# Start-up of the gated graph kernel: split weight loads, eight-bank weight products, and preparation of layers 1 and 2, the second graph's mask and `wh_lo` deferred or moved to another engine

A Trainium2 kernel in raw Bass, reviewed for correctness before it was run.

## The reference

~~~python
import numpy as np
import jax
import jax.numpy as jnp
def _softmax(x, axis=-1):
    return jax.nn.softmax(x, axis=axis)
def _gelu(x):
    return jax.nn.gelu(x, approximate=True)
def _silu(x):
    return jax.nn.silu(x)
def _sigmoid(x):
    return jax.nn.sigmoid(x)
def _layernorm(x, axis=-1, eps=1e-5):
    m = jnp.mean(x, axis=axis, keepdims=True)
    v = jnp.var(x, axis=axis, keepdims=True)
    return (x - m) / jnp.sqrt(v + eps)
def _scatter_add(tgt, idx, src, axis=0):
    return tgt.at[idx].add(src)
def _segment_sum(src, seg, n):
    return jax.ops.segment_sum(src, seg, n)
kernel_name = 'mk_adj_preln_d1_adj_256_2d266e'
def setup_inputs(seed: int = 0):
    np.random.seed(seed)
    _w = jnp.asarray
    def _rec_inputs():
        import jax
        import jax.numpy as jnp
        _gk = jax.random.key(seed)
        x = -0.0002928 + 1 * jax.random.normal(jax.random.fold_in(_gk, 1), (32, 512, 256), jnp.float32)
        _w = (1.0 + jnp.arange(512, dtype=jnp.float32)) ** -0.5
        _w = _w / _w.mean()
        _pij = jnp.clip(0.0078125 * _w[:, None] * _w[None, :], 0.0, 1.0)
        _a = jax.random.uniform(jax.random.fold_in(_gk, 2), (32, 512, 512)) < _pij
        adj = _a.astype(jnp.int32)
        return x, adj
    x, adj = _rec_inputs()
    def _L0_gnn_setup():
        import jax, jax.numpy as jnp
        import numpy as np
        OUT = 256
        NUM_LAYERS = 3
        def _gru_cell(inp, h, w_ih, w_hh, b_ih, b_hh):
            gi = inp @ w_ih.T + b_ih
            gh = h @ w_hh.T + b_hh
            i_r, i_z, i_n = jnp.split(gi, 3, axis=-1)
            h_r, h_z, h_n = jnp.split(gh, 3, axis=-1)
            r = jax.nn.sigmoid(i_r + h_r)
            z = jax.nn.sigmoid(i_z + h_z)
            n = jnp.tanh(i_n + r * h_n)
            return (1.0 - z) * n + z * h
        key = jax.random.key(seed)
        ks = jax.random.split(key, 8)
        B, N, D = (32, 512, 256)
        x = jax.random.normal(ks[0], (B, N, D), dtype=jnp.float32)
        adj = jax.random.randint(ks[1], (B, N, N), 0, 2, dtype=jnp.int32)
        s = 1.0 / np.sqrt(OUT)
        weight = jax.random.uniform(ks[2], (NUM_LAYERS, OUT, OUT), jnp.float32, -s, s)
        w_ih = jax.random.uniform(ks[3], (3 * OUT, OUT), jnp.float32, -s, s)
        w_hh = jax.random.uniform(ks[4], (3 * OUT, OUT), jnp.float32, -s, s)
        b_ih = jax.random.uniform(ks[5], (3 * OUT,), jnp.float32, -s, s)
        b_hh = jax.random.uniform(ks[6], (3 * OUT,), jnp.float32, -s, s)
        return {'x': x, 'adj': adj, 'weight': weight, 'w_ih': w_ih, 'w_hh': w_hh, 'b_ih': b_ih, 'b_hh': b_hh}
    _L0_gnn_all = _L0_gnn_setup()
    _L0_gnn_in = {k: v for k, v in _L0_gnn_all.items() if k in ('weight', 'w_ih', 'w_hh', 'b_ih', 'b_hh', )}
    del _L0_gnn_all
    return {
        "x": x,
        "adj": adj,
        "L0_gnn_weight": _L0_gnn_in["weight"],
        "L0_gnn_w_ih": _L0_gnn_in["w_ih"],
        "L0_gnn_w_hh": _L0_gnn_in["w_hh"],
        "L0_gnn_b_ih": _L0_gnn_in["b_ih"],
        "L0_gnn_b_hh": _L0_gnn_in["b_hh"],
    }
def reference(x, adj, L0_gnn_weight, L0_gnn_w_ih, L0_gnn_w_hh, L0_gnn_b_ih, L0_gnn_b_hh):
    import jax
    import jax.numpy as jnp
    def _L0_gnn_ref(x, adj, weight, w_ih, w_hh, b_ih, b_hh):
        import jax, jax.numpy as jnp
        import numpy as np
        OUT = 256
        NUM_LAYERS = 3
        def _gru_cell(inp, h, w_ih, w_hh, b_ih, b_hh):
            gi = inp @ w_ih.T + b_ih
            gh = h @ w_hh.T + b_hh
            i_r, i_z, i_n = jnp.split(gi, 3, axis=-1)
            h_r, h_z, h_n = jnp.split(gh, 3, axis=-1)
            r = jax.nn.sigmoid(i_r + h_r)
            z = jax.nn.sigmoid(i_z + h_z)
            n = jnp.tanh(i_n + r * h_n)
            return (1.0 - z) * n + z * h
        A = (adj != 0).astype(x.dtype)
        h = x
        L = weight.shape[0]
        for i in range(L):
            m = jnp.einsum('bnd,de->bne', h, weight[i])
            aggr = jnp.einsum('bst,bsd->btd', A, m)
            h = _gru_cell(aggr, h, w_ih, w_hh, b_ih, b_hh)
        return h
    h = jnp.maximum(_layernorm(x, axis=-1), 0.0)
    x = x + _L0_gnn_ref(h, adj, L0_gnn_weight, L0_gnn_w_ih, L0_gnn_w_hh, L0_gnn_b_ih, L0_gnn_b_hh)
    return x
_drawn_inputs = setup_inputs
def setup_inputs(seed=0):
    import zlib
    import numpy as np
    out = dict(_drawn_inputs(seed))
    spreads = {}
    factors = {'L0_gnn_b_hh': 3.304}
    for name, (base, spread) in spreads.items():
        noise = np.random.default_rng([zlib.crc32(name.encode()), seed]).standard_normal(out[name].shape)
        drawn = base * np.exp(spread * noise) if base else spread * noise
        out[name] = jnp.asarray(drawn.astype(out[name].dtype))
    for name, factor in factors.items():
        out[name] = (out[name] * factor).astype(out[name].dtype)
    return out
~~~

## The kernel before

This version passed the check below.

~~~python
from contextlib import ExitStack
import concourse.bass as bass
from concourse import mybir
F32 = mybir.dt.float32
F16 = mybir.dt.float16
I32 = mybir.dt.int32
ALU = mybir.AluOpType
ACT = mybir.ActivationFunctionType
AX = mybir.AxisListType
P = 128
H_SCALE = 2.0 ** 11
AGG_SCALE = 2.0 ** 2
LN_EPS = 1e-5
POW2_BITS = 0x7F800000
def gnn_kernel(nc, x, adj, w_t, wih_t, whh_t, bih, bhh, out):
    B, N, D = x.shape
    LAYERS = w_t.shape[0]
    GATES = wih_t.shape[1]
    SC = N // P
    DC = D // P
    GC = GATES // P
    PAIRS = B // 2
    ITEMS = 2 * LAYERS
    SPLITS = ITEMS - 2
    WCOLS = GATES // 2
    WPRODS = LAYERS * DC * 2
    ctx = ExitStack()
    with ctx:
        def sb(name, shape, dt):
            return ctx.enter_context(nc.sbuf_tensor(name, shape, dt))
        def bank(name, shape, dt):
            return ctx.enter_context(nc.psum_tensor(name, shape, dt))
        def sem(name):
            return ctx.enter_context(nc.semaphore(name))
        w_sb = sb("w_sb", [P, LAYERS, DC, D], F32)
        wih_sb = sb("wih_sb", [P, DC, GATES], F32)
        whh_sb = sb("whh_sb", [P, DC, GATES], F32)
        wx_hi = sb("wx_hi", [P, LAYERS, DC, GATES], F16)
        wx_lo = sb("wx_lo", [P, LAYERS, DC, GATES], F16)
        wh_hi = sb("wh_hi", [P, DC, GATES], F16)
        wh_lo = sb("wh_lo", [P, DC, GATES], F16)
        bih_sb = sb("bih_sb", [P, GC], F32)
        bhh_sb = sb("bhh_sb", [P, GC], F32)
        bsum = sb("bsum", [P, GC], F32)
        bhn = sb("bhn", [P, DC], F32)
        ident_h = sb("ident_h", [P, P], F16)
        ident_f = sb("ident_f", [P, P], F32)
        minus_half = sb("minus_half", [P, SC], F32)
        wmax = sb("wmax", [P, 3], F32)
        wmax_all = sb("wmax_all", [P, 3], F32)
        bound = sb("bound", [P, 2], F32)
        pow2 = sb("pow2", [P, 1], F32)
        rpow2 = sb("rpow2", [P, 1], F32)
        gate_unscale = sb("gate_unscale", [P, 1], F32)
        gate_scale = sb("gate_scale", [P, 1], F32)
        wx_scale = sb("wx_scale", [P, 1], F32)
        wh_scale = sb("wh_scale", [P, 1], F32)
        adj_in = [sb(f"adj_in{m}", [P, SC, N], I32) for m in range(2)]
        mask = [sb(f"mask{m}", [P, SC, N], F16) for m in range(2)]
        x_in = [sb(f"x_in{m}", [P, SC, D], F32) for m in range(2)]
        x_out = [sb(f"x_out{m}", [P, SC, D], F32) for m in range(2)]
        nat_hi = [sb(f"nat_hi{m}", [P, SC, D], F16) for m in range(2)]
        nat_lo = [sb(f"nat_lo{m}", [P, SC, D], F16) for m in range(2)]
        hT_hi = [[sb(f"hT_hi{m}_{s}", [P, DC, N], F16) for s in range(2)] for m in range(2)]
        hT_lo = [[sb(f"hT_lo{m}_{s}", [P, DC, N], F16) for s in range(2)] for m in range(2)]
        hT = [sb(f"hT{m}", [P, DC, N], F32) for m in range(2)]
        ln_st = [sb(f"ln_st{m}", [P, SC, 6], F32) for m in range(2)]
        ln_mv = [sb(f"ln_mv{m}", [P, SC, 2], F32) for m in range(2)]
        ln_ve = [sb(f"ln_ve{m}", [P, SC], F32) for m in range(2)]
        ln_rstd = [sb(f"ln_rstd{m}", [P, SC], F32) for m in range(2)]
        ln_rs = [sb(f"ln_rs{m}", [P, SC], F32) for m in range(2)]
        ln_y = [sb(f"ln_y{m}", [P, SC, D], F32) for m in range(2)]
        agg_hi = sb("agg_hi", [P, DC, N], F16)
        agg_lo = sb("agg_lo", [P, DC, N], F16)
        r_sb = sb("r_sb", [P, DC, N], F32)
        z_sb = sb("z_sb", [P, DC, N], F32)
        n_sb = sb("n_sb", [P, DC, N], F32)
        pre_sb = sb("pre_sb", [P, DC, N], F32)
        dif_sb = sb("dif_sb", [P, DC, N], F32)
        agg_ps = [bank(f"agg_ps{j}", [P, N], F32) for j in range(DC)]
        r_ps = bank("r_ps", [P, N], F32)
        z_ps = bank("z_ps", [P, N], F32)
        in_ps = bank("in_ps", [P, N], F32)
        hn_ps = bank("hn_ps", [P, N], F32)
        turn_ps = [bank(f"turn_ps{i}", [P, 512], F32) for i in range(2)]
        turn_h = [t[:, :].bitcast(F16) for t in turn_ps]
        prod_ps = [r_ps, z_ps, in_ps, hn_ps]
        w_loaded = sem("w_loaded")
        whh_loaded = sem("whh_loaded")
        b_loaded = sem("b_loaded")
        consts_cleared = sem("consts_cleared")
        consts_ready = sem("consts_ready")
        wmax_ready = sem("wmax_ready")
        wmax_all_ready = sem("wmax_all_ready")
        scale_step = sem("scale_step")
        scales_ready = sem("scales_ready")
        biases_ready = sem("biases_ready")
        prod_ready = sem("prod_ready")
        prod_hi_ready = sem("prod_hi_ready")
        prod_lo_ready = sem("prod_lo_ready")
        wh_hi_ready = sem("wh_hi_ready")
        wh_lo_ready = sem("wh_lo_ready")
        x_loaded = [sem(f"x_loaded{m}") for m in range(2)]
        adj_loaded = [sem(f"adj_loaded{m}") for m in range(2)]
        stored = [sem(f"stored{m}") for m in range(2)]
        x_copied = sem("x_copied")
        mask_ready = sem("mask_ready")
        ln_stats = sem("ln_stats")
        ln_aggr = sem("ln_aggr")
        ln_eps_added = sem("ln_eps_added")
        ln_rstd_ready = sem("ln_rstd_ready")
        ln_rs_ready = sem("ln_rs_ready")
        ln_centered = sem("ln_centered")
        ln_hi_ready = sem("ln_hi_ready")
        ln_lo_ready = sem("ln_lo_ready")
        h0_summed = sem("h0_summed")
        out_turned = sem("out_turned")
        out_added = sem("out_added")
        turned_hi = sem("turned_hi")
        turned_lo = sem("turned_lo")
        turned_hi_copied = sem("turned_hi_copied")
        turned_lo_copied = sem("turned_lo_copied")
        agg_ready = sem("agg_ready")
        r_ready = sem("r_ready")
        z_ready = sem("z_ready")
        in_ready = sem("in_ready")
        hn_ready = sem("hn_ready")
        agg_hi_ready = sem("agg_hi_ready")
        agg_lo_ready = sem("agg_lo_ready")
        r_sig = sem("r_sig")
        z_sig = sem("z_sig")
        n_tanh = sem("n_tanh")
        gated = sem("gated")
        pre_ready = sem("pre_ready")
        dif_ready = sem("dif_ready")
        zdif_ready = sem("zdif_ready")
        h_new = sem("h_new")
        h_hi_ready = sem("h_hi_ready")
        h_lo_ready = sem("h_lo_ready")
        def graphs(p, m):
            return 2 * p + (m + 1)
        def loads(p):
            return 16 * p + 16
        def items(p, q):
            return ITEMS * p + (q + 1)
        def halves(p, q, j):
            return DC * ITEMS * p + (DC * q + j + 1)
        def splits(p, q, j):
            return DC * SPLITS * p + (DC * q + j + 1)
        block = ctx.enter_context(nc.Block())
        @block.sync
        def _(sp):
            def graph(t, p, m):
                return t[bass.ds(2 * p + m, 1)].rearrange("b (c p) f -> (b p) c f", p=P)
            def load_adj(p, m):
                sp.dma_start(adj_in[m][:, :, :], graph(adj, p, m)).then_inc(adj_loaded[m], 16)
            def load_x(p, m):
                sp.dma_start(x_in[m][:, :, :], graph(x, p, m)).then_inc(x_loaded[m], 16)
            def store(p, m):
                sp.wait_ge(out_added, 2 * graphs(p, m))
                sp.dma_start(graph(out, p, m), x_out[m][:, :, :]).then_inc(stored[m], 16)
            def pair(p, first=False, last=False):
                if not last:
                    for m in range(2):
                        sp.wait_ge(mask_ready, graphs(p, m))
                        load_adj(p + 1, m)
                if not first:
                    for m in range(2):
                        store(p - 1, m)
                if not last:
                    for m in range(2):
                        sp.wait_ge(x_copied, graphs(p, m))
                        load_x(p + 1, m)
            sp.dma_start(w_sb[:, :, :, :], w_t.rearrange("l (c p) d -> p l c d", p=P)).then_inc(w_loaded, 16)
            sp.dma_start(wih_sb[:, :, :], wih_t.rearrange("(c p) g -> p c g", p=P)).then_inc(w_loaded, 16)
            load_x(0, 0)
            sp.dma_start(whh_sb[:, :, :], whh_t.rearrange("(c p) g -> p c g", p=P)).then_inc(whh_loaded, 16)
            load_adj(0, 0)
            sp.dma_start(bih_sb[:, :], bih).then_inc(b_loaded, 16)
            sp.dma_start(bhh_sb[:, :], bhh).then_inc(b_loaded, 16)
            load_x(0, 1)
            load_adj(0, 1)
            pair(0, first=True)
            with sp.Fori(1, PAIRS - 1) as p:
                pair(p)
            pair(PAIRS - 1, last=True)
            for m in range(2):
                store(PAIRS - 1, m)
            for m in range(2):
                sp.wait_ge(stored[m], loads(PAIRS - 1))
        @block.gpsimd
        def _(pool):
            pool.memset(ident_h[:, :], 0.0).then_inc(consts_cleared, 1)
            pool.memset(ident_f[:, :], 0.0).then_inc(consts_cleared, 1)
            pool.memset(minus_half[:, :], -0.5).then_inc(consts_cleared, 1)
            pool.wait_ge(consts_cleared, 3)
            for t in (ident_h, ident_f):
                pool.affine_select(out=t[:, :], in_=t[:, :], compare_op=ALU.not_equal, fill=1.0, base=0,
                                   pattern=[[-1, P]], channel_multiplier=1).then_inc(consts_ready, 1)
            def rstd(p, m):
                pool.wait_ge(ln_eps_added, graphs(p, m))
                pool.tensor_tensor(ln_rstd[m][:, :], ln_ve[m][:, :], minus_half[:, :],
                                   ALU.pow).then_inc(ln_rstd_ready, 1)
            rstd(0, 0)
            pool.wait_ge(wmax_ready, 3)
            pool.partition_all_reduce(wmax_all[:, :], wmax[:, :], P,
                                      bass.bass_isa.ReduceOp.max).then_inc(wmax_all_ready, 1)
            rstd(0, 1)
            rstd(1, 0)
            rstd(1, 1)
            with pool.Fori(1, PAIRS - 1) as p:
                for m in range(2):
                    rstd(p + 1, m)
        @block.scalar
        def _(act):
            def ln_hi(m):
                act.activation(nat_hi[m][:, :, :], ln_y[m][:, :, :], ACT.Relu).then_inc(ln_hi_ready, 1)
            def copy_turned_hi(l, m):
                dst = hT_hi[m][0] if l == 0 else nat_hi[m]
                act.activation(dst[:, :, :].rearrange("p a b -> p (a b)"), turn_h[0],
                               ACT.Copy).then_inc(turned_hi_copied, 1)
            def copy_x(p, m, first):
                act.wait_ge(x_loaded[m], loads(p))
                if not first:
                    act.wait_ge(stored[m], loads(p - 1))
                act.activation(x_out[m][:, :, :], x_in[m][:, :, :], ACT.Copy).then_inc(x_copied, 1)
            def gates(p, q, j):
                l, m = q // 2, q % 2
                act.wait_ge(r_ready, halves(p, q, j))
                act.activation(r_sb[:, j, :], r_ps[:, :], ACT.Sigmoid, bias=bsum[:, j:j + 1],
                               scale=gate_unscale[:, 0:1]).then_inc(r_sig, 1)
                act.wait_ge(pre_ready, halves(p, q, j))
                act.activation(n_sb[:, j, :], pre_sb[:, j, :], ACT.Tanh, bias=bih_sb[:, 2 * DC + j:2 * DC + j + 1],
                               scale=gate_unscale[:, 0:1]).then_inc(n_tanh, 1)
                act.wait_ge(z_ready, halves(p, q, j))
                act.activation(z_sb[:, j, :], z_ps[:, :], ACT.Sigmoid, bias=bsum[:, DC + j:DC + j + 1],
                               scale=gate_unscale[:, 0:1]).then_inc(z_sig, 1)
                if l < LAYERS - 1:
                    act.wait_ge(h_new, halves(p, q, j))
                    act.activation(hT_hi[m][(l + 1) % 2][:, j, :], hT[m][:, j, :], ACT.Copy,
                                   scale=H_SCALE).then_inc(h_hi_ready, 1)
            def item(p, q, first, last):
                m = q % 2
                for j in range(DC):
                    act.wait_ge(agg_ready, halves(p, q, j))
                    act.activation(agg_hi[:, j, :], agg_ps[j][:, :], ACT.Copy,
                                   scale=AGG_SCALE / H_SCALE).then_inc(agg_hi_ready, 1)
                if 2 <= q < 4:
                    copy_x(p, m, first)
                gates(p, q, 0)
                if q < ITEMS - 1 or not last:
                    act.wait_ge(turned_hi, items(p, q + 1))
                    copy_turned_hi((q + 1) % ITEMS // 2, (q + 1) % 2)
                gates(p, q, 1)
                if q >= ITEMS - 2 and not last:
                    act.wait_ge(ln_centered, graphs(p + 1, m))
                    ln_hi(m)
            def pair(p, first=False, last=False):
                for q in range(ITEMS):
                    item(p, q, first, last)
            for m in range(2):
                act.wait_ge(ln_centered, graphs(0, m))
                ln_hi(m)
                if m == 0:
                    act.wait_ge(scales_ready, 4)
                    act.wait_ge(whh_loaded, 16)
                    act.activation(wh_hi[:, :, :], whh_sb[:, :, :], ACT.Copy,
                                   scale=wh_scale[:, 0:1]).then_inc(wh_hi_ready, 1)
                    for n in range(WPRODS):
                        l, c, g = n // (2 * DC), n // 2 % DC, n % 2
                        act.wait_ge(prod_ready, n + 1)
                        act.activation(wx_hi[:, l, c, g * WCOLS:(g + 1) * WCOLS], prod_ps[n % 4][:, 0:WCOLS],
                                       ACT.Copy, scale=wx_scale[:, 0:1]).then_inc(prod_hi_ready, 1)
                    act.wait_ge(turned_hi, 1)
                    copy_turned_hi(0, 0)
                    act.wait_ge(biases_ready, 2)
            pair(0, first=True)
            with act.Fori(1, PAIRS - 1) as p:
                pair(p)
            pair(PAIRS - 1, last=True)
        @block.vector
        def _(dve):
            def ln_statistics(m):
                for c in range(SC):
                    dve.bn_stats(ln_st[m][:, c, :], x_in[m][:, c, :]).then_inc(ln_stats, 1)
            def ln_mean_var(m):
                for c in range(SC):
                    dve.bn_aggr(ln_mv[m][:, c, :], ln_st[m][:, c, :]).then_inc(ln_aggr, 1)
            def ln_eps(m):
                dve.tensor_scalar(ln_ve[m][:, :], ln_mv[m][:, :, 1], LN_EPS, None, ALU.add).then_inc(ln_eps_added, 1)
            def ln_scale(m):
                dve.tensor_scalar(ln_rs[m][:, :], ln_rstd[m][:, :], H_SCALE, None, ALU.mult).then_inc(ln_rs_ready, 1)
            def ln_center(m):
                for c in range(SC):
                    last = dve.tensor_scalar(ln_y[m][:, c, :], x_in[m][:, c, :], ln_mv[m][:, c, 0:1],
                                             ln_rs[m][:, c:c + 1], ALU.subtract, ALU.mult)
                last.then_inc(ln_centered, 1)
            def ln_lo(m):
                dve.scalar_tensor_tensor(out=nat_lo[m][:, :, :], in0=ln_y[m][:, :, :], scalar=0.0,
                                         in1=nat_hi[m][:, :, :], op0=ALU.max, op1=ALU.subtract).then_inc(ln_lo_ready, 1)
            def make_mask(m):
                dve.tensor_scalar(mask[m][:, :, :], adj_in[m][:, :, :], 0.0, None,
                                  ALU.not_equal).then_inc(mask_ready, 1)
            def copy_turned_lo(p, q):
                l, m = q % ITEMS // 2, q % 2
                dst = hT_lo[m][0] if l == 0 else nat_lo[m]
                dve.wait_ge(turned_lo, items(p, q))
                dve.tensor_copy(dst[:, :, :].rearrange("p a b -> p (a b)"), turn_h[1]).then_inc(turned_lo_copied, 1)
            def sum_h0(p, m):
                dve.wait_ge(turned_hi_copied, items(p, m))
                dve.wait_ge(turned_lo_copied, items(p, m))
                dve.tensor_tensor(hT[m][:, :, :], hT_hi[m][0][:, :, :], hT_lo[m][0][:, :, :],
                                  ALU.add).then_inc(h0_summed, 1)
            def add_out(p, m):
                for i in range(2):
                    dve.wait_ge(out_turned, 2 * graphs(p, m) + (i - 1))
                    part = x_out[m][:, i * SC // 2:(i + 1) * SC // 2, :].rearrange("p c f -> p (c f)")
                    dve.tensor_tensor(part, turn_ps[i][:, :], part, ALU.add).then_inc(out_added, 1)
            def pre_n(p, q, j):
                dve.wait_ge(r_sig, halves(p, q, j))
                dve.wait_ge(hn_ready, halves(p, q, j))
                dve.scalar_tensor_tensor(out=pre_sb[:, j, :], in0=hn_ps[:, :], scalar=bhn[:, j:j + 1],
                                         in1=r_sb[:, j, :], op0=ALU.add, op1=ALU.mult).then_inc(gated, 1)
                dve.wait_ge(in_ready, halves(p, q, j))
                dve.wait_ge(gated, halves(p, q, j))
                dve.tensor_tensor(pre_sb[:, j, :], in_ps[:, :], pre_sb[:, j, :], ALU.add).then_inc(pre_ready, 1)
            def update(p, q, j):
                l, m = q // 2, q % 2
                dve.wait_ge(n_tanh, halves(p, q, j))
                if l == 0:
                    dve.wait_ge(h0_summed, graphs(p, m))
                    dve.scalar_tensor_tensor(out=dif_sb[:, j, :], in0=hT[m][:, j, :], scalar=1.0 / H_SCALE,
                                             in1=n_sb[:, j, :], op0=ALU.mult, op1=ALU.subtract).then_inc(dif_ready, 1)
                else:
                    dve.tensor_tensor(dif_sb[:, j, :], hT[m][:, j, :], n_sb[:, j, :],
                                      ALU.subtract).then_inc(dif_ready, 1)
                dve.wait_ge(z_sig, halves(p, q, j))
                dve.wait_ge(dif_ready, halves(p, q, j))
                dve.tensor_tensor(dif_sb[:, j, :], z_sb[:, j, :], dif_sb[:, j, :], ALU.mult).then_inc(zdif_ready, 1)
                dve.wait_ge(zdif_ready, halves(p, q, j))
                dve.tensor_tensor(hT[m][:, j, :], n_sb[:, j, :], dif_sb[:, j, :], ALU.add).then_inc(h_new, 1)
            def update_lo(p, q, j):
                l, m = q // 2, q % 2
                dve.wait_ge(h_hi_ready, splits(p, q, j))
                dve.scalar_tensor_tensor(out=hT_lo[m][(l + 1) % 2][:, j, :], in0=hT[m][:, j, :], scalar=H_SCALE,
                                         in1=hT_hi[m][(l + 1) % 2][:, j, :], op0=ALU.mult,
                                         op1=ALU.subtract).then_inc(h_lo_ready, 1)
            def item(p, q, first, last):
                l, m = q // 2, q % 2
                ahead = q >= ITEMS - 2 and not last
                for j in range(DC):
                    dve.wait_ge(agg_hi_ready, halves(p, q, j))
                    dve.scalar_tensor_tensor(out=agg_lo[:, j, :], in0=agg_ps[j][:, :], scalar=AGG_SCALE / H_SCALE,
                                             in1=agg_hi[:, j, :], op0=ALU.mult,
                                             op1=ALU.subtract).then_inc(agg_lo_ready, 1)
                if q < 2 and not first:
                    add_out(p - 1, m)
                if l == 0:
                    sum_h0(p, m)
                if ahead:
                    dve.wait_ge(x_loaded[m], loads(p + 1))
                    ln_statistics(m)
                pre_n(p, q, 0)
                if ahead:
                    dve.wait_ge(ln_stats, SC * graphs(p + 1, m))
                update(p, q, 0)
                if l < LAYERS - 1:
                    update_lo(p, q, 0)
                if ahead:
                    ln_mean_var(m)
                if q < ITEMS - 1 or not last:
                    copy_turned_lo(p, q + 1)
                if ahead:
                    dve.wait_ge(ln_aggr, SC * graphs(p + 1, m))
                    ln_eps(m)
                    dve.wait_ge(adj_loaded[m], loads(p + 1))
                    make_mask(m)
                    dve.wait_ge(ln_rstd_ready, graphs(p + 1, m))
                    ln_scale(m)
                pre_n(p, q, 1)
                if ahead:
                    dve.wait_ge(ln_rs_ready, graphs(p + 1, m))
                    ln_center(m)
                update(p, q, 1)
                if l < LAYERS - 1:
                    update_lo(p, q, 1)
                if ahead:
                    dve.wait_ge(ln_hi_ready, graphs(p + 1, m))
                    ln_lo(m)
            def pair(p, first=False, last=False):
                for q in range(ITEMS):
                    item(p, q, first, last)
            def first_ln(m):
                dve.wait_ge(x_loaded[m], 16)
                ln_statistics(m)
                dve.wait_ge(ln_stats, SC * (m + 1))
                ln_mean_var(m)
                dve.wait_ge(ln_aggr, SC * (m + 1))
                ln_eps(m)
            dve.wait_ge(w_loaded, 32)
            dve.tensor_reduce(wmax[:, 0:1], w_sb[:, :, :, :].rearrange("p a b c -> p (a b c)"), AX.X, ALU.max,
                              apply_absolute_value=True).then_inc(wmax_ready, 1)
            dve.tensor_reduce(wmax[:, 1:2], wih_sb[:, :, :].rearrange("p a b -> p (a b)"), AX.X, ALU.max,
                              apply_absolute_value=True).then_inc(wmax_ready, 1)
            first_ln(0)
            dve.wait_ge(whh_loaded, 16)
            dve.tensor_reduce(wmax[:, 2:3], whh_sb[:, :, :].rearrange("p a b -> p (a b)"), AX.X, ALU.max,
                              apply_absolute_value=True).then_inc(wmax_ready, 1)
            dve.wait_ge(ln_rstd_ready, 1)
            ln_scale(0)
            dve.wait_ge(ln_rs_ready, 1)
            ln_center(0)
            dve.wait_ge(wmax_all_ready, 1)
            dve.scalar_tensor_tensor(out=bound[:, 0:1], in0=wmax_all[:, 0:1], scalar=D / AGG_SCALE,
                                     in1=wmax_all[:, 1:2], op0=ALU.mult, op1=ALU.mult).then_inc(scale_step, 1)
            dve.wait_ge(scale_step, 1)
            dve.scalar_tensor_tensor(out=bound[:, 1:2], in0=wmax_all[:, 2:3], scalar=1.0 / H_SCALE,
                                     in1=bound[:, 0:1], op0=ALU.mult, op1=ALU.max).then_inc(scale_step, 1)
            dve.wait_ge(scale_step, 2)
            dve.tensor_scalar(bound[:, 0:1], bound[:, 1:2], 1e-30, None, ALU.max).then_inc(scale_step, 1)
            dve.wait_ge(scale_step, 3)
            dve.tensor_scalar(pow2[:, :].bitcast(I32), bound[:, 0:1].bitcast(I32), POW2_BITS, None,
                              ALU.bitwise_and).then_inc(scale_step, 1)
            dve.wait_ge(scale_step, 4)
            dve.reciprocal(rpow2[:, :], pow2[:, :]).then_inc(scale_step, 1)
            dve.wait_ge(scale_step, 5)
            dve.tensor_scalar(wx_scale[:, :], rpow2[:, :], 2.0 ** 14 / AGG_SCALE, None,
                              ALU.mult).then_inc(scales_ready, 1)
            dve.tensor_scalar(wh_scale[:, :], rpow2[:, :], 2.0 ** 14 / H_SCALE, None,
                              ALU.mult).then_inc(scales_ready, 1)
            dve.tensor_scalar(gate_scale[:, :], rpow2[:, :], 2.0 ** 14, None, ALU.mult).then_inc(scales_ready, 1)
            dve.tensor_scalar(gate_unscale[:, :], pow2[:, :], 2.0 ** -14, None, ALU.mult).then_inc(scales_ready, 1)
            dve.wait_ge(b_loaded, 32)
            dve.tensor_tensor(bsum[:, :], bih_sb[:, :], bhh_sb[:, :], ALU.add).then_inc(biases_ready, 1)
            dve.wait_ge(scales_ready, 4)
            dve.tensor_scalar(bhn[:, :], bhh_sb[:, 2 * DC:3 * DC], gate_scale[:, 0:1], None,
                              ALU.mult).then_inc(biases_ready, 1)
            dve.wait_ge(ln_hi_ready, 1)
            ln_lo(0)
            dve.wait_ge(adj_loaded[0], 16)
            make_mask(0)
            dve.wait_ge(wh_hi_ready, 1)
            dve.scalar_tensor_tensor(out=wh_lo[:, :, :], in0=whh_sb[:, :, :], scalar=wh_scale[:, 0:1],
                                     in1=wh_hi[:, :, :], op0=ALU.mult, op1=ALU.subtract).then_inc(wh_lo_ready, 1)
            for n in range(WPRODS):
                l, c, g = n // (2 * DC), n // 2 % DC, n % 2
                dve.wait_ge(prod_hi_ready, n + 1)
                dve.scalar_tensor_tensor(out=wx_lo[:, l, c, g * WCOLS:(g + 1) * WCOLS],
                                         in0=prod_ps[n % 4][:, 0:WCOLS], scalar=wx_scale[:, 0:1],
                                         in1=wx_hi[:, l, c, g * WCOLS:(g + 1) * WCOLS], op0=ALU.mult,
                                         op1=ALU.subtract).then_inc(prod_lo_ready, 1)
            copy_turned_lo(0, 0)
            first_ln(1)
            dve.wait_ge(adj_loaded[1], 16)
            make_mask(1)
            dve.wait_ge(ln_rstd_ready, 2)
            ln_scale(1)
            dve.wait_ge(ln_rs_ready, 2)
            ln_center(1)
            dve.wait_ge(ln_hi_ready, 2)
            ln_lo(1)
            dve.wait_ge(biases_ready, 2)
            pair(0, first=True)
            with dve.Fori(1, PAIRS - 1) as p:
                pair(p)
            pair(PAIRS - 1, last=True)
            for m in range(2):
                add_out(PAIRS - 1, m)
        @block.tensor
        def _(pe):
            def turn(p, q):
                l, m = q % ITEMS // 2, q % 2
                for i, (nat, tr, done) in enumerate(((nat_hi[m], hT_hi[m][l % 2], turned_hi),
                                                     (nat_lo[m], hT_lo[m][l % 2], turned_lo))):
                    for c in range(SC):
                        for d in range(DC):
                            if l == 0:
                                at, src = d * N + c * P, nat[:, c, d * P:(d + 1) * P]
                            else:
                                at, src = c * D + d * P, tr[:, d, c * P:(c + 1) * P]
                            last = pe.transpose(turn_h[i][:, at:at + P], src, ident_h[:, :])
                    last.then_inc(done, 1)
            def turn_out(m):
                for i in range(2):
                    for c in range(SC // 2):
                        for d in range(DC):
                            at = c * D + d * P
                            t0 = (i * SC // 2 + c) * P
                            last = pe.transpose(turn_ps[i][:, at:at + P], hT[m][:, d, t0:t0 + P], ident_f[:, :])
                    last.then_inc(out_turned, 1)
            def hidden(dst, l, m, g, stop):
                hi, lo = hT_hi[m][l % 2], hT_lo[m][l % 2]
                cols = slice(g * P, (g + 1) * P)
                for d in range(DC):
                    pe.matmul(dst[:, :], wh_hi[:, d, cols], hi[:, d, :], start=d == 0, stop=False)
                    pe.matmul(dst[:, :], wh_hi[:, d, cols], lo[:, d, :], start=False, stop=False)
                    last = pe.matmul(dst[:, :], wh_lo[:, d, cols], hi[:, d, :], start=False,
                                     stop=stop and d == DC - 1)
                return last
            def incoming(dst, l, g, start):
                cols = slice(g * P, (g + 1) * P)
                for d in range(DC):
                    pe.matmul(dst[:, :], wx_hi[:, l, d, cols], agg_hi[:, d, :], start=start and d == 0, stop=False)
                    pe.matmul(dst[:, :], wx_lo[:, l, d, cols], agg_hi[:, d, :], start=False, stop=False)
                    last = pe.matmul(dst[:, :], wx_hi[:, l, d, cols], agg_lo[:, d, :], start=False,
                                     stop=d == DC - 1)
                return last
            def item(p, q, first, last):
                l, m = q // 2, q % 2
                before = not (first and q == 0)
                if q < 2 and not first:
                    pe.wait_ge(turned_hi_copied, items(p, q))
                    pe.wait_ge(turned_lo_copied, items(p, q))
                    pe.wait_ge(h_new, halves(p - 1, ITEMS - 2 + m, DC - 1))
                    turn_out(m)
                if l == 0:
                    pe.wait_ge(mask_ready, graphs(p, m))
                else:
                    pe.wait_ge(turned_hi_copied, items(p, q))
                    pe.wait_ge(turned_lo_copied, items(p, q))
                for j in range(DC):
                    cols = slice(j * P, (j + 1) * P)
                    for c in range(SC):
                        pe.matmul(agg_ps[j][:, :], nat_hi[m][:, c, cols], mask[m][:, c, :],
                                  start=c == 0, stop=False)
                        mm = pe.matmul(agg_ps[j][:, :], nat_lo[m][:, c, cols], mask[m][:, c, :],
                                       start=False, stop=c == SC - 1)
                    mm.then_inc(agg_ready, 1)
                if l == 0:
                    pe.wait_ge(turned_hi_copied, items(p, q))
                    pe.wait_ge(turned_lo_copied, items(p, q))
                if before:
                    pe.wait_ge(pre_ready, halves(p, q - 1, DC - 1))
                hidden(hn_ps, l, m, 2 * DC, True).then_inc(hn_ready, 1)
                hidden(r_ps, l, m, 0, False)
                if before:
                    pe.wait_ge(z_sig, halves(p, q - 1, DC - 1))
                hidden(z_ps, l, m, DC, False)
                pe.wait_ge(agg_hi_ready, halves(p, q, DC - 1))
                pe.wait_ge(agg_lo_ready, halves(p, q, DC - 1))
                incoming(r_ps, l, 0, False).then_inc(r_ready, 1)
                incoming(in_ps, l, 2 * DC, True).then_inc(in_ready, 1)
                incoming(z_ps, l, DC, False).then_inc(z_ready, 1)
                if q < ITEMS - 1 or not last:
                    nl = (q + 1) % ITEMS // 2
                    nm = (q + 1) % 2
                    if nl == 0:
                        pe.wait_ge(ln_hi_ready, graphs(p + (q + 1) // ITEMS, nm))
                        pe.wait_ge(ln_lo_ready, graphs(p + (q + 1) // ITEMS, nm))
                    else:
                        pe.wait_ge(h_hi_ready, splits(p, q - 1, DC - 1))
                        pe.wait_ge(h_lo_ready, splits(p, q - 1, DC - 1))
                    if q < 2 and not first:
                        pe.wait_ge(out_added, 2 * graphs(p - 1, m))
                    turn(p, q + 1)
                pe.wait_ge(r_sig, halves(p, q, 0))
                hidden(r_ps, l, m, 1, False)
                incoming(r_ps, l, 1, False).then_inc(r_ready, 1)
                pe.wait_ge(gated, halves(p, q, 0))
                hidden(hn_ps, l, m, 2 * DC + 1, True).then_inc(hn_ready, 1)
                pe.wait_ge(pre_ready, halves(p, q, 0))
                incoming(in_ps, l, 2 * DC + 1, True).then_inc(in_ready, 1)
                pe.wait_ge(z_sig, halves(p, q, 0))
                hidden(z_ps, l, m, DC + 1, False)
                incoming(z_ps, l, DC + 1, False).then_inc(z_ready, 1)
            def pair(p, first=False, last=False):
                for q in range(ITEMS):
                    item(p, q, first, last)
            pe.wait_ge(w_loaded, 32)
            for n in range(WPRODS):
                l, c, g = n // (2 * DC), n // 2 % DC, n % 2
                if n >= 4:
                    pe.wait_ge(prod_lo_ready, n - 3)
                for e in range(DC):
                    mm = pe.matmul(prod_ps[n % 4][:, 0:WCOLS], w_sb[:, l, e, c * P:(c + 1) * P],
                                   wih_sb[:, e, g * WCOLS:(g + 1) * WCOLS], start=e == 0, stop=e == DC - 1)
                mm.then_inc(prod_ready, 1)
            pe.wait_ge(consts_ready, 2)
            pe.wait_ge(ln_hi_ready, 1)
            pe.wait_ge(ln_lo_ready, 1)
            turn(0, 0)
            pe.wait_ge(wh_lo_ready, 1)
            pe.wait_ge(prod_lo_ready, WPRODS)
            pair(0, first=True)
            with pe.Fori(1, PAIRS - 1) as p:
                pair(p)
            pair(PAIRS - 1, last=True)
            pe.wait_ge(h_new, halves(PAIRS - 1, ITEMS - 2, DC - 1))
            turn_out(0)
            pe.wait_ge(h_new, halves(PAIRS - 1, ITEMS - 1, DC - 1))
            pe.wait_ge(out_added, 2 * graphs(PAIRS - 1, 0))
            turn_out(1)
def kernel(x, adj, L0_gnn_weight, L0_gnn_w_ih, L0_gnn_w_hh, L0_gnn_b_ih, L0_gnn_b_hh):
    import numpy as np
    import concourse.bacc as bacc
    from concourse.bass_utils import run_bass_kernel_spmd
    arrays = {
        "x": np.ascontiguousarray(x),
        "adj": np.ascontiguousarray(adj),
        "w_t": np.ascontiguousarray(np.transpose(L0_gnn_weight, (0, 2, 1))),
        "wih_t": np.ascontiguousarray(np.transpose(L0_gnn_w_ih)),
        "whh_t": np.ascontiguousarray(np.transpose(L0_gnn_w_hh)),
        "bih": np.ascontiguousarray(np.transpose(np.reshape(L0_gnn_b_ih, (-1, P)))),
        "bhh": np.ascontiguousarray(np.transpose(np.reshape(L0_gnn_b_hh, (-1, P)))),
    }
    nc = bacc.Bacc("TRN2", target_bir_lowering=False, num_devices=1)
    args = [nc.dram_tensor(k, a.shape, mybir.dt.from_np(a.dtype), kind="ExternalInput").ap()
            for k, a in arrays.items()]
    args.append(nc.dram_tensor("out", x.shape, F32, kind="ExternalOutput").ap())
    gnn_kernel(nc, *args)
    r = run_bass_kernel_spmd(nc, [arrays], core_ids=[0])
    return r.results[0]["out"]
~~~

## The change

The change shortens the time before the first graph's matmuls can run. Weights arrive layer by layer, so the tensor engine can begin the combined products `w @ wih` early. The twelve products use all eight PSUM banks. Layer 0's products stay in PSUM until the scales are known, while those of layers 1 and 2 are parked unscaled in `prod_sb`. Their fp16 high and low splits are made inside the first two items of pair 0. The low part of `whh` moves to gpsimd, and the second graph's mask and `ln_lo` move into item 0.

~~~diff
--- before.py
+++ after.py
@@ -23,8 +23,9 @@
     ITEMS = 2 * LAYERS
     SPLITS = ITEMS - 2
     WCOLS = GATES // 2
     WPRODS = LAYERS * DC * 2
+    PER_LAYER = DC * 2
     ctx = ExitStack()
     with ctx:
         def sb(name, shape, dt):
             return ctx.enter_context(nc.sbuf_tensor(name, shape, dt))
@@ -38,8 +39,10 @@
         wx_hi = sb("wx_hi", [P, LAYERS, DC, GATES], F16)
         wx_lo = sb("wx_lo", [P, LAYERS, DC, GATES], F16)
         wh_hi = sb("wh_hi", [P, DC, GATES], F16)
         wh_lo = sb("wh_lo", [P, DC, GATES], F16)
+        prod_sb = sb("prod_sb", [P, LAYERS - 1, DC, GATES], F32)
+        whs_sb = sb("whs_sb", [P, DC, GATES], F32)
         bih_sb = sb("bih_sb", [P, GC], F32)
         bhh_sb = sb("bhh_sb", [P, GC], F32)
         bsum = sb("bsum", [P, GC], F32)
         bhn = sb("bhn", [P, DC], F32)
@@ -83,10 +86,12 @@
         in_ps = bank("in_ps", [P, N], F32)
         hn_ps = bank("hn_ps", [P, N], F32)
         turn_ps = [bank(f"turn_ps{i}", [P, 512], F32) for i in range(2)]
         turn_h = [t[:, :].bitcast(F16) for t in turn_ps]
-        prod_ps = [r_ps, z_ps, in_ps, hn_ps]
+        prod_ps = [r_ps, z_ps, in_ps, hn_ps, turn_ps[0], turn_ps[1], agg_ps[0], agg_ps[1]]
+        w0_loaded = sem("w0_loaded")
         w_loaded = sem("w_loaded")
+        wih_loaded = sem("wih_loaded")
         whh_loaded = sem("whh_loaded")
         b_loaded = sem("b_loaded")
         consts_cleared = sem("consts_cleared")
         consts_ready = sem("consts_ready")
@@ -95,10 +100,12 @@
         scale_step = sem("scale_step")
         scales_ready = sem("scales_ready")
         biases_ready = sem("biases_ready")
         prod_ready = sem("prod_ready")
-        prod_hi_ready = sem("prod_hi_ready")
-        prod_lo_ready = sem("prod_lo_ready")
+        prod_copied = sem("prod_copied")
+        wx_hi_ready = sem("wx_hi_ready")
+        wx_lo_ready = sem("wx_lo_ready")
+        whs_ready = sem("whs_ready")
         wh_hi_ready = sem("wh_hi_ready")
         wh_lo_ready = sem("wh_lo_ready")
         x_loaded = [sem(f"x_loaded{m}") for m in range(2)]
         adj_loaded = [sem(f"adj_loaded{m}") for m in range(2)]
@@ -146,8 +153,13 @@
         def halves(p, q, j):
             return DC * ITEMS * p + (DC * q + j + 1)
         def splits(p, q, j):
             return DC * SPLITS * p + (DC * q + j + 1)
+        def product(n):
+            l, c, g = n // PER_LAYER, n // 2 % DC, n % 2
+            return l, c, slice(g * WCOLS, (g + 1) * WCOLS)
+        def product_bank(n):
+            return prod_ps[n if n < PER_LAYER else PER_LAYER + n % PER_LAYER][:, 0:WCOLS]
         block = ctx.enter_context(nc.Block())
         @block.sync
         def _(sp):
             def graph(t, p, m):
@@ -170,15 +182,18 @@
                 if not last:
                     for m in range(2):
                         sp.wait_ge(x_copied, graphs(p, m))
                         load_x(p + 1, m)
-            sp.dma_start(w_sb[:, :, :, :], w_t.rearrange("l (c p) d -> p l c d", p=P)).then_inc(w_loaded, 16)
-            sp.dma_start(wih_sb[:, :, :], wih_t.rearrange("(c p) g -> p c g", p=P)).then_inc(w_loaded, 16)
+            w_v = w_t.rearrange("l (c p) d -> p l c d", p=P)
+            sp.dma_start(w_sb[:, 0, :, :], w_v[:, 0, :, :]).then_inc(w0_loaded, 16)
+            sp.dma_start(wih_sb[:, :, :], wih_t.rearrange("(c p) g -> p c g", p=P)).then_inc(wih_loaded, 16)
+            for l in range(1, LAYERS):
+                sp.dma_start(w_sb[:, l, :, :], w_v[:, l, :, :]).then_inc(w_loaded, 16)
+            sp.dma_start(whh_sb[:, :, :], whh_t.rearrange("(c p) g -> p c g", p=P)).then_inc(whh_loaded, 16)
             load_x(0, 0)
-            sp.dma_start(whh_sb[:, :, :], whh_t.rearrange("(c p) g -> p c g", p=P)).then_inc(whh_loaded, 16)
-            load_adj(0, 0)
             sp.dma_start(bih_sb[:, :], bih).then_inc(b_loaded, 16)
             sp.dma_start(bhh_sb[:, :], bhh).then_inc(b_loaded, 16)
+            load_adj(0, 0)
             load_x(0, 1)
             load_adj(0, 1)
             pair(0, first=True)
             with sp.Fori(1, PAIRS - 1) as p:
@@ -205,8 +220,12 @@
             pool.wait_ge(wmax_ready, 3)
             pool.partition_all_reduce(wmax_all[:, :], wmax[:, :], P,
                                       bass.bass_isa.ReduceOp.max).then_inc(wmax_all_ready, 1)
             rstd(0, 1)
+            pool.wait_ge(whs_ready, 1)
+            pool.wait_ge(wh_hi_ready, 1)
+            pool.tensor_tensor(wh_lo[:, :, :], whs_sb[:, :, :], wh_hi[:, :, :],
+                               ALU.subtract).then_inc(wh_lo_ready, 1)
             rstd(1, 0)
             rstd(1, 1)
             with pool.Fori(1, PAIRS - 1) as p:
                 for m in range(2):
@@ -247,8 +266,11 @@
                                    scale=AGG_SCALE / H_SCALE).then_inc(agg_hi_ready, 1)
                 if 2 <= q < 4:
                     copy_x(p, m, first)
                 gates(p, q, 0)
+                if first and q + 1 < LAYERS:
+                    act.activation(wx_hi[:, q + 1, :, :], prod_sb[:, q, :, :], ACT.Copy,
+                                   scale=wx_scale[:, 0:1]).then_inc(wx_hi_ready, 1)
                 if q < ITEMS - 1 or not last:
                     act.wait_ge(turned_hi, items(p, q + 1))
                     copy_turned_hi((q + 1) % ITEMS // 2, (q + 1) % 2)
                 gates(p, q, 1)
@@ -257,24 +279,33 @@
                     ln_hi(m)
             def pair(p, first=False, last=False):
                 for q in range(ITEMS):
                     item(p, q, first, last)
-            for m in range(2):
-                act.wait_ge(ln_centered, graphs(0, m))
-                ln_hi(m)
-                if m == 0:
-                    act.wait_ge(scales_ready, 4)
-                    act.wait_ge(whh_loaded, 16)
-                    act.activation(wh_hi[:, :, :], whh_sb[:, :, :], ACT.Copy,
-                                   scale=wh_scale[:, 0:1]).then_inc(wh_hi_ready, 1)
-                    for n in range(WPRODS):
-                        l, c, g = n // (2 * DC), n // 2 % DC, n % 2
-                        act.wait_ge(prod_ready, n + 1)
-                        act.activation(wx_hi[:, l, c, g * WCOLS:(g + 1) * WCOLS], prod_ps[n % 4][:, 0:WCOLS],
-                                       ACT.Copy, scale=wx_scale[:, 0:1]).then_inc(prod_hi_ready, 1)
-                    act.wait_ge(turned_hi, 1)
-                    copy_turned_hi(0, 0)
-                    act.wait_ge(biases_ready, 2)
+            def copy_product(n):
+                l, c, cols = product(n)
+                act.wait_ge(prod_ready, n + 1)
+                act.activation(prod_sb[:, l - 1, c, cols], product_bank(n), ACT.Copy).then_inc(prod_copied, 1)
+            for n in range(PER_LAYER, 2 * PER_LAYER):
+                copy_product(n)
+            act.wait_ge(scales_ready, 4)
+            for n in range(PER_LAYER):
+                l, c, cols = product(n)
+                act.activation(wx_hi[:, l, c, cols], product_bank(n), ACT.Copy,
+                               scale=wx_scale[:, 0:1]).then_inc(wx_hi_ready, 1)
+            act.wait_ge(ln_centered, 1)
+            ln_hi(0)
+            act.activation(wh_hi[:, :, :], whh_sb[:, :, :], ACT.Copy,
+                           scale=wh_scale[:, 0:1]).then_inc(wh_hi_ready, 1)
+            copy_product(2 * PER_LAYER)
+            act.activation(whs_sb[:, :, :], whh_sb[:, :, :], ACT.Copy,
+                           scale=wh_scale[:, 0:1]).then_inc(whs_ready, 1)
+            for n in range(2 * PER_LAYER + 1, WPRODS):
+                copy_product(n)
+            act.wait_ge(turned_hi, 1)
+            copy_turned_hi(0, 0)
+            act.wait_ge(ln_centered, 2)
+            ln_hi(1)
+            act.wait_ge(biases_ready, 2)
             pair(0, first=True)
             with act.Fori(1, PAIRS - 1) as p:
                 pair(p)
             pair(PAIRS - 1, last=True)
@@ -356,8 +387,11 @@
                 if q < 2 and not first:
                     add_out(p - 1, m)
                 if l == 0:
                     sum_h0(p, m)
+                if first and q == 0:
+                    dve.wait_ge(ln_hi_ready, 2)
+                    ln_lo(1)
                 if ahead:
                     dve.wait_ge(x_loaded[m], loads(p + 1))
                     ln_statistics(m)
                 pre_n(p, q, 0)
@@ -369,8 +403,16 @@
                 if ahead:
                     ln_mean_var(m)
                 if q < ITEMS - 1 or not last:
                     copy_turned_lo(p, q + 1)
+                if first and q == 0:
+                    dve.wait_ge(adj_loaded[1], 16)
+                    make_mask(1)
+                if first and q + 1 < LAYERS:
+                    dve.wait_ge(wx_hi_ready, PER_LAYER + q + 1)
+                    dve.scalar_tensor_tensor(out=wx_lo[:, q + 1, :, :], in0=prod_sb[:, q, :, :],
+                                             scalar=wx_scale[:, 0:1], in1=wx_hi[:, q + 1, :, :], op0=ALU.mult,
+                                             op1=ALU.subtract).then_inc(wx_lo_ready, 1)
                 if ahead:
                     dve.wait_ge(ln_aggr, SC * graphs(p + 1, m))
                     ln_eps(m)
                     dve.wait_ge(adj_loaded[m], loads(p + 1))
@@ -396,21 +438,19 @@
                 dve.wait_ge(ln_stats, SC * (m + 1))
                 ln_mean_var(m)
                 dve.wait_ge(ln_aggr, SC * (m + 1))
                 ln_eps(m)
-            dve.wait_ge(w_loaded, 32)
+            dve.wait_ge(wih_loaded, 16)
+            dve.tensor_reduce(wmax[:, 1:2], wih_sb[:, :, :].rearrange("p a b -> p (a b)"), AX.X, ALU.max,
+                              apply_absolute_value=True).then_inc(wmax_ready, 1)
+            dve.wait_ge(w0_loaded, 16)
+            dve.wait_ge(w_loaded, 16 * (LAYERS - 1))
             dve.tensor_reduce(wmax[:, 0:1], w_sb[:, :, :, :].rearrange("p a b c -> p (a b c)"), AX.X, ALU.max,
                               apply_absolute_value=True).then_inc(wmax_ready, 1)
-            dve.tensor_reduce(wmax[:, 1:2], wih_sb[:, :, :].rearrange("p a b -> p (a b)"), AX.X, ALU.max,
-                              apply_absolute_value=True).then_inc(wmax_ready, 1)
-            first_ln(0)
             dve.wait_ge(whh_loaded, 16)
             dve.tensor_reduce(wmax[:, 2:3], whh_sb[:, :, :].rearrange("p a b -> p (a b)"), AX.X, ALU.max,
                               apply_absolute_value=True).then_inc(wmax_ready, 1)
-            dve.wait_ge(ln_rstd_ready, 1)
-            ln_scale(0)
-            dve.wait_ge(ln_rs_ready, 1)
-            ln_center(0)
+            first_ln(0)
             dve.wait_ge(wmax_all_ready, 1)
             dve.scalar_tensor_tensor(out=bound[:, 0:1], in0=wmax_all[:, 0:1], scalar=D / AGG_SCALE,
                                      in1=wmax_all[:, 1:2], op0=ALU.mult, op1=ALU.mult).then_inc(scale_step, 1)
             dve.wait_ge(scale_step, 1)
@@ -434,32 +474,28 @@
             dve.tensor_tensor(bsum[:, :], bih_sb[:, :], bhh_sb[:, :], ALU.add).then_inc(biases_ready, 1)
             dve.wait_ge(scales_ready, 4)
             dve.tensor_scalar(bhn[:, :], bhh_sb[:, 2 * DC:3 * DC], gate_scale[:, 0:1], None,
                               ALU.mult).then_inc(biases_ready, 1)
+            dve.wait_ge(ln_rstd_ready, 1)
+            ln_scale(0)
+            dve.wait_ge(ln_rs_ready, 1)
+            ln_center(0)
+            for n in range(PER_LAYER):
+                l, c, cols = product(n)
+                dve.wait_ge(wx_hi_ready, n + 1)
+                dve.scalar_tensor_tensor(out=wx_lo[:, l, c, cols], in0=product_bank(n), scalar=wx_scale[:, 0:1],
+                                         in1=wx_hi[:, l, c, cols], op0=ALU.mult,
+                                         op1=ALU.subtract).then_inc(wx_lo_ready, 1)
             dve.wait_ge(ln_hi_ready, 1)
             ln_lo(0)
             dve.wait_ge(adj_loaded[0], 16)
             make_mask(0)
-            dve.wait_ge(wh_hi_ready, 1)
-            dve.scalar_tensor_tensor(out=wh_lo[:, :, :], in0=whh_sb[:, :, :], scalar=wh_scale[:, 0:1],
-                                     in1=wh_hi[:, :, :], op0=ALU.mult, op1=ALU.subtract).then_inc(wh_lo_ready, 1)
-            for n in range(WPRODS):
-                l, c, g = n // (2 * DC), n // 2 % DC, n % 2
-                dve.wait_ge(prod_hi_ready, n + 1)
-                dve.scalar_tensor_tensor(out=wx_lo[:, l, c, g * WCOLS:(g + 1) * WCOLS],
-                                         in0=prod_ps[n % 4][:, 0:WCOLS], scalar=wx_scale[:, 0:1],
-                                         in1=wx_hi[:, l, c, g * WCOLS:(g + 1) * WCOLS], op0=ALU.mult,
-                                         op1=ALU.subtract).then_inc(prod_lo_ready, 1)
+            first_ln(1)
             copy_turned_lo(0, 0)
-            first_ln(1)
-            dve.wait_ge(adj_loaded[1], 16)
-            make_mask(1)
             dve.wait_ge(ln_rstd_ready, 2)
             ln_scale(1)
             dve.wait_ge(ln_rs_ready, 2)
             ln_center(1)
-            dve.wait_ge(ln_hi_ready, 2)
-            ln_lo(1)
             dve.wait_ge(biases_ready, 2)
             pair(0, first=True)
             with dve.Fori(1, PAIRS - 1) as p:
                 pair(p)
@@ -528,8 +564,13 @@
                     mm.then_inc(agg_ready, 1)
                 if l == 0:
                     pe.wait_ge(turned_hi_copied, items(p, q))
                     pe.wait_ge(turned_lo_copied, items(p, q))
+                if not before:
+                    pe.wait_ge(wh_lo_ready, 1)
+                    pe.wait_ge(wx_lo_ready, PER_LAYER)
+                if first and q == 2 * l and l > 0:
+                    pe.wait_ge(wx_lo_ready, PER_LAYER + l)
                 if before:
                     pe.wait_ge(pre_ready, halves(p, q - 1, DC - 1))
                 hidden(hn_ps, l, m, 2 * DC, True).then_inc(hn_ready, 1)
                 hidden(r_ps, l, m, 0, False)
@@ -565,23 +606,25 @@
                 incoming(z_ps, l, DC + 1, False).then_inc(z_ready, 1)
             def pair(p, first=False, last=False):
                 for q in range(ITEMS):
                     item(p, q, first, last)
-            pe.wait_ge(w_loaded, 32)
+            pe.wait_ge(w0_loaded, 16)
+            pe.wait_ge(wih_loaded, 16)
             for n in range(WPRODS):
-                l, c, g = n // (2 * DC), n // 2 % DC, n % 2
-                if n >= 4:
-                    pe.wait_ge(prod_lo_ready, n - 3)
+                l, c, cols = product(n)
+                if n == PER_LAYER:
+                    pe.wait_ge(w_loaded, 16 * (LAYERS - 1))
+                if n >= 2 * PER_LAYER:
+                    pe.wait_ge(prod_copied, n + 1 - 2 * PER_LAYER)
                 for e in range(DC):
-                    mm = pe.matmul(prod_ps[n % 4][:, 0:WCOLS], w_sb[:, l, e, c * P:(c + 1) * P],
-                                   wih_sb[:, e, g * WCOLS:(g + 1) * WCOLS], start=e == 0, stop=e == DC - 1)
+                    mm = pe.matmul(product_bank(n), w_sb[:, l, e, c * P:(c + 1) * P], wih_sb[:, e, cols],
+                                   start=e == 0, stop=e == DC - 1)
                 mm.then_inc(prod_ready, 1)
             pe.wait_ge(consts_ready, 2)
             pe.wait_ge(ln_hi_ready, 1)
             pe.wait_ge(ln_lo_ready, 1)
+            pe.wait_ge(prod_copied, WPRODS - PER_LAYER)
             turn(0, 0)
-            pe.wait_ge(wh_lo_ready, 1)
-            pe.wait_ge(prod_lo_ready, WPRODS)
             pair(0, first=True)
             with pe.Fori(1, PAIRS - 1) as p:
                 pair(p)
             pair(PAIRS - 1, last=True)
~~~

## The check

The check is the build for the chip, then a run in the instruction-level simulator with its race detector on. The run must end, and the outputs must be finite and agree with the reference within bounds. The ways it can end:

A. it passes
B. a data race: two accesses to the same memory (SBUF, PSUM or DRAM) that nothing orders, a PSUM bank conflict among them
C. a semaphore race: a wait that different increments can meet, or an increment or clear that is not ordered with a wait and can change what the wait sees
D. deadlock or hang: instructions wait on each other for ever, whether the build finds the cycle, the simulator stops, or the run times out
E. NaN or inf turns up in an output or on the way
F. wrong values: finite, but they differ from the reference by more than the check allows
G. a read of memory that was never written or still holds another tile's data, or an access out of bounds
H. the build refuses the kernel: no space, an operand or instruction that the hardware rules do not allow, or a check of the builder such as low-precision accumulation
I. the chip stops the program with an error

## The review, before the run

Sizes: `PER_LAYER` = 4, `WPRODS` = 12, `ITEMS` = 6, `DC` = 2.

**Product banks (highest risk).**
- Products 0–3 go to r, z, in and hn. Products 4–7 and 8–11 both go to turn0, turn1, agg0 and agg1.
- Reuse by product n ≥ 8 is held by `pe.wait_ge(prod_copied, n + 1 - 2 * PER_LAYER)`, which is 1..4. ACT copies 4–7 first and in order, so each bank is free.
- `turn(0, 0)` and the first agg matmuls follow `prod_copied` 8, and there are exactly 8 copies.
- The r/z/in/hn banks are read by ACT, then by DVE. PE overwrites them only after `pe.wait_ge(wx_lo_ready, PER_LAYER)`, and DVE's fourth increment follows `wx_hi_ready` 4. No bank is shared in flight.
- ACT reads products 0–3 with no wait of their own, but it has already waited for `prod_ready` 5 and more.

**`prod_sb`.** ACT writes it and reads it again in items 0 and 1 without a direct wait. The order is closed by a round trip: `prod_copied` 8 → PE `turn(0, 0)` → `turned_hi` 1 → ACT. DVE reads it after `wx_hi_ready` 5 or 6, which orders it too.

**`wx_hi`/`wx_lo` for layers 1 and 2.**
- ACT raises `wx_hi_ready` to 5 and 6 in items 0 and 1. DVE waits for `PER_LAYER + q + 1`, the same values.
- PE waits for `wx_lo_ready` 5 at q = 2 and 6 at q = 4, before any `incoming` of that layer.
- These writes and PE's layer-0 reads touch disjoint byte ranges.

**`wh_hi`, `whs_sb`, `wh_lo`.**
- ACT lost its direct wait on `whh_loaded`. However, `scales_ready` 4 follows the all-reduce, which follows DVE's `whh_loaded` wait.
- Pool waits for both `whs_ready` and `wh_hi_ready`. PE waits for `wh_lo_ready`, which also covers `wh_hi`.
- The scale is a power of two, so fp32 `whs_sb` minus `wh_hi` gives the old result. No operand is in PSUM, which the Trainium skill's GPSIMD page forbids to this engine.

**Deadlock.**
- Pool's `rstd(0, 0)` needs only `first_ln(0)`, and the all-reduce then needs three reductions already issued.
- ACT waits for scales after copying 4–7; the scales do not depend on ACT.
- DVE's `wx_lo` loop needs ACT's four `wx_hi`, issued before ACT waits for `ln_centered`.
- `first_ln(1)` precedes DVE's wait on `turned_lo`. Pool can therefore pass `rstd(0, 1)` and reach `wh_lo` before PE needs it.
- In item 0, `ln_lo(1)` waits for ACT's `ln_hi(1)`, issued before its pair, and precedes PE's `turn(0, 1)`.
- ACT's `wx_hi` for layer 1 comes after `gates(0,0,0)`, whose `h_new` DVE gives before waiting for 5.
- SP's wait for `mask_ready` 2 is met in item 0, and nothing before that needs SP's later loads.

**Loads.** `w_loaded` takes two DMAs and is awaited at the full 32. `w0_loaded` and `wih_loaded` have one DMA each. `adj_loaded[1]` cannot reach 32 before the wait for 16 is done, because the next load needs `mask_ready` 2. `x_in[1]` is reloaded after `x_copied`, and ACT had waited for `ln_centered` 2 first.

**Counts.** `mask_ready`, `ln_lo_ready`, `ln_hi_ready` and `ln_eps_added` all stand at 2 before the ahead work, as before. The new waits are gated by `first`, so the loop body is unchanged.

**Space and shapes.** New buffers take 12288 + 6144 bytes per partition, for a total near 170 KB, below the roughly 208 KiB given by the skill's SBUF page. The 384-column fp32 product fits a bank. Indices from `product(n)` match the old formula, and `l - 1` is 0 or 1.

**PSUM bits.** Each product closes with start and stop. Later groups in those banks begin with start, and fp16 transposes already followed fp32 transposes in the turn banks.

**Numerics.** The products are parked in fp32 and scaled later by the same power of two.

Least trust: the unwaited ACT reread of `prod_sb`, which rests on the PE round trip, and the mixed-dtype gpsimd subtract.

A 90%, B 3%, C 1%, D 2%, E 0.5%, F 1%, G 0.5%, H 1.5%, I 0.5%

Forecast: A.

## The result

The version passed the check.

## Why

The version passed the check. No run with a part left out is shown, so what follows comes from the code. Every slip below is not run.

**Banks of products 4 to 11.** Products 8–11 reuse the four banks of 4–7. `pe.wait_ge(prod_copied, n + 1 - 2 * PER_LAYER)` gives 1, 2, 3, 4 for n = 8..11. ACT copies 4–7 first and in that order, so each bank is read before it is rewritten. With the `+ 1` dropped, n = 8 would wait for 0, and PE could write `turn_ps[0]` while ACT still reads product 4.

**The hand-over to the transposes.** `pe.wait_ge(prod_copied, WPRODS - PER_LAYER)` waits for 8, and ACT makes exactly 8 copies: four, then product 8, then three. Nothing else holds `turn(0, 0)` back for the last four. PE's `ln_hi_ready` and `ln_lo_ready` waits can be met before ACT copies product 8. Without this line the transposes and the first aggregation could overwrite banks that ACT is still reading. The same line starts the chain `prod_copied` 8, `turn(0, 0)`, `turned_hi` 1, which orders ACT's later read of `prod_sb` after its own writes.

**Banks of products 0 to 3.** These hold unscaled values until the scales exist. DVE reads them last. PE reaches them after `pe.wait_ge(wx_lo_ready, PER_LAYER)`. DVE's loop also precedes `ln_lo(0)` in its queue, so the `ln_lo_ready` 1 that PE awaits gives the same order a second time.

**Weights of layers 1 and 2.** ACT brings `wx_hi_ready` from 4 to 5 in item 0 and to 6 in item 1, and DVE waits for those values. PE waits for `wx_lo_ready` 5 at q = 2 and 6 at q = 4. DVE queues each of these splits before that item's `pre_n(p, q, 1)`, whose `pre_ready` PE also awaits in the next item. The explicit wait is therefore not the only order here.

**`wh_lo`.** Pool writes it after `whs_ready` and `wh_hi_ready`. Only `pe.wait_ge(wh_lo_ready, 1)` orders PE's first reads, in item 0 of pair 0, after it. Without that line PE could read bytes never written.

**No circular wait.**
- In DVE's item 0, `update(p, q, 0)` stands before `dve.wait_ge(wx_hi_ready, PER_LAYER + q + 1)`. In ACT's item, the `h_new` wait inside `gates(p, q, 0)` stands before the activation that raises `wx_hi_ready`. Had DVE's wait stood before its `update`, DVE would wait for ACT and ACT for DVE.
- PE's `wh_lo_ready` wait comes after `turn(0, 0)`. Pool's `rstd(0, 1)` comes before the `wh_lo` subtract and needs DVE's `first_ln(1)`. Two moves together would close a cycle: PE's wait placed directly before `turn(0, 0)`, and `first_ln(1)` placed after `copy_turned_lo(0, 0)`. Either move alone would not.

**Numbers.** The scales derive from a value masked by `POW2_BITS`, so they are powers of two. Parking the products in fp32 and scaling later therefore changes no rounding, short of overflow or underflow. The same holds for `whs_sb`.

The evidence does not settle how close the outputs came to the bounds, which of the doubled waits the detector relied on, or whether the start became faster.

## On a chip

No chip run is shown, so the gain in start-up time and the behaviour of the float32-minus-float16 subtract on gpsimd remain open there. The Trainium skill's PSUM page says that two engines on one bank and quadrant at once end the run with an error status. By the code, every bank handed between PE, ACT and DVE in the changed part is ordered by a semaphore.

## The review in hindsight

The forecast was right. The deciding step was counting the copies against the bank reuse, 1..4 for products 8–11 and exactly 8 before `turn(0, 0)`, and then following that last wait on through `turned_hi` to ACT's later reads of `prod_sb`. That one wait serves the four shared banks and `prod_sb`, and the review found both uses.

One deadlock line is right, but it gives only one of two reasons, each of which rules that cycle out. The review says "`first_ln(1)` precedes DVE's wait on `turned_lo`. Pool can therefore pass `rstd(0, 1)`". With the older order there would still be no cycle, because `turn(0, 0)` needs from Pool only work queued before `rstd(0, 1)` (the identities, `rstd(0, 0)` and the all-reduce), and so `turned_lo` 1 would come anyway. The place of PE's `wh_lo_ready` wait, after that turn, is the second reason, and the review did not give it.

The review also did not note that the `wx_lo_ready` waits are doubled by queue order on DVE, while `wh_lo_ready` and the final `prod_copied` wait stand alone. That would have shown where a slip matters most.

## What to carry to other kernels

When a change parks results in banks that later code owns, count the reads out of each bank and find the wait that holds the next owner back. Here, for the turn and aggregation banks, it is the wait for all 8 copies before the first transpose; for the gate banks it is the wait for `wx_lo_ready` 4.
When one-time preparation moves into the first trip of the main work, place each new wait against the waits around it on both engines: the partner must be able to reach its increment without needing anything behind the waiter.
Separate the waits that are doubled by queue order from those that stand alone, and check the latter first.
